# A change to a kernel

A Trainium2 kernel in Tile. Each change is traced through the code before it is run; then its result is given, and at the end why.

## The inputs

From the reference program:

~~~python
kernel_name = 'mk_conv_seq_d4_conv_nchw192_388dd7'
~~~

The reference program's inputs, by name, type and shape:

~~~text
x: float32 [4, 192, 64, 64]
L0_conv_ln_g: float32 [192]
L0_conv_ln_b: float32 [192]
L0_conv_m1_in_w: float32 [768, 192]
L0_conv_m1_conv_w: float32 [384, 4]
L0_conv_m1_conv_b: float32 [384]
L0_conv_m1_x_w: float32 [44, 384]
L0_conv_m1_dt_w: float32 [384, 12]
L0_conv_m1_dt_b: float32 [384]
L0_conv_m1_A_log: float32 [384, 16]
L0_conv_m1_D: float32 [384]
L0_conv_m1_out_w: float32 [192, 384]
L0_conv_m2_in_w: float32 [768, 192]
L0_conv_m2_conv_w: float32 [384, 4]
L0_conv_m2_conv_b: float32 [384]
L0_conv_m2_x_w: float32 [44, 384]
L0_conv_m2_dt_w: float32 [384, 12]
L0_conv_m2_dt_b: float32 [384]
L0_conv_m2_A_log: float32 [384, 16]
L0_conv_m2_D: float32 [384]
L0_conv_m2_out_w: float32 [192, 384]
L1_conv_ln1_g: float32 [192]
L1_conv_ln1_b: float32 [192]
L1_conv_in_proj_w: float32 [768, 192]
L1_conv_conv1d_w: float32 [384, 1, 3]
L1_conv_conv1d_b: float32 [384]
L1_conv_x_proj_w: float32 [44, 384]
L1_conv_dt_proj_w: float32 [384, 12]
L1_conv_dt_proj_b: float32 [384]
L1_conv_A_log: float32 [384, 16]
L1_conv_Dskip: float32 [384]
L1_conv_out_proj_w: float32 [192, 384]
L1_conv_dw_w: float32 [192, 1, 3, 3]
L1_conv_bn_g: float32 [192]
L1_conv_bn_b: float32 [192]
L1_conv_bn_mean: float32 [192]
L1_conv_bn_var: float32 [192]
L1_conv_ln2_g: float32 [192]
L1_conv_ln2_b: float32 [192]
L1_conv_mlp_w1: float32 [768, 192]
L1_conv_mlp_b1: float32 [768]
L1_conv_mlp_w2: float32 [192, 768]
L1_conv_mlp_b2: float32 [192]
L2_conv_w1: float32 [48, 192]
L2_conv_gamma: float32 [48]
L2_conv_beta: float32 [48]
L2_conv_running_mean: float32 [48]
L2_conv_running_var: float32 [48]
L2_conv_w2: float32 [1728, 48]
L2_conv_b2: float32 [1728]
L2_conv_bias: float32 [192]
L3_conv_norm1_g: float32 [192]
L3_conv_norm1_b: float32 [192]
L3_conv_w_sed: float32 [16, 192, 192]
L3_conv_proj_w: float32 [192, 192]
L3_conv_proj_b: float32 [192]
L3_conv_norm2_g: float32 [192]
L3_conv_norm2_b: float32 [192]
L3_conv_fc1_w: float32 [192, 768]
L3_conv_fc1_b: float32 [768]
L3_conv_fc2_w: float32 [768, 192]
L3_conv_fc2_b: float32 [192]
~~~

## The kernel

This version passes the check below. Parts that the changes do not touch are left out, as marked.

~~~python
from collections import deque
from contextlib import ExitStack
import numpy as np
import concourse.bacc as bacc
import concourse.bass as bass
import concourse.tile as tile
from concourse import mybir
from concourse._compat import with_exitstack
from concourse.bass_utils import run_bass_kernel_spmd
from concourse.masks import make_identity
F32 = mybir.dt.float32
AF = mybir.ActivationFunctionType
ALU = mybir.AluOpType
AX = mybir.AxisListType
PSUM = bass.MemoryType.PSUM
DRAM = bass.MemoryType.DRAM
NB = 4
C = 192
CP = 96
HW = 64
L = HW * HW
DI = 384
ND = DI // 128
NS = 16
RK = 12
HID = 768
NH = HID // 128
T = 512
NT = L // T
NQ = 12
# ... lines 31 to 34 left out
class Pack:
    def __init__(self, parts):
        self.parts, self.arrays, self.at, self.width = parts, [], {}, 0
    def add(self, name, a):
        shape = a.shape[1:]
        n = int(np.prod(shape))
        assert a.shape[0] == self.parts
        self.at[name] = (self.width, shape)
        self.arrays.append(a.reshape(self.parts, n))
        self.width += n
# ... lines 45 to 48 left out
        for name, (at, shape) in self.at.items():
# ... lines 50 to 59 left out
def sedenion_signs():
# ... lines 61 to 65 left out
    def mult(a, b):
# ... lines 67 to 70 left out
        a1, a2, b1, b2 = a[:h], a[h:], b[:h], b[h:]
        return np.concatenate(
            [mult(a1, b1) - mult(conj(b2), a2), mult(b2, a1) + mult(a2, conj(b1))]
        )
    eye = np.eye(16)
    return [[int(mult(eye[i], eye[i ^ k])[k]) for k in range(16)] for i in range(16)]
class Background:
    def __init__(self):
        self.queue = deque()
    def add(self, gen):
        self.queue.append(gen)
    def step(self):
        while self.queue:
            try:
                next(self.queue[0])
                return
            except StopIteration:
                self.queue.popleft()
# ... lines 89 to 139 stand in the diff
        nc.vector.memset(self.eps, EPS)
        self.minus_half = const.tile([128, T // 128], F32, name="minus_half")
# ... lines 142 to 161 stand in the diff
                    var[:, q : q + 1],
                    sq[:, k, bass.ts(q, 128)],
                    self.mean_w[:, 0:1],
# ... lines 165 to 176 stand in the diff
                rs[:, q : q + 1].to_broadcast([128, CP]),
                self.ident,
# ... lines 179 to 217 stand in the diff
                    h[:, m, :],
# ... lines 219 to 228 stand in the diff
        self.mean_w = const.tile([CP, CP], F32, name="mean_w")
        nc.vector.memset(self.mean_w, 1.0 / C)
        self.eps = const.tile([128, 1], F32, name="eps")
        nc.vector.memset(self.eps, EPS)
        self.ident = const.tile([128, 128], F32, name="ident")
        make_identity(nc, self.ident)
    def run(self, x, g, b, out):
        nc = self.nc
        nq = T // 128
        mean = self.psum.tile([CP, T], F32, name="mean", tag="mm")
        for k in range(2):
            nc.tensor.matmul(mean, self.mean_w, x[:, k, :], start=(k == 0), stop=(k == 1))
        d = self.work.tile([CP, 2, T], F32, name="ln_d", bufs=1)
        nc.vector.tensor_tensor(d, x, mean.unsqueeze(1).broadcast_to([CP, 2, T]), ALU.subtract)
# ... lines 243 to 245 left out
        var = self.psum.tile([128, nq], F32, name="var", tag="mm")
# ... lines 247 to 255 left out
        rs = self.work.tile([128, nq], F32, name="ln_rs", bufs=2)
        nc.scalar.activation(rs, var, AF.Sqrt, bias=self.eps)
        nc.vector.reciprocal(rs, rs)
        yield
        rb = self.psum.tile([CP, T], F32, name="rb", tag="mm")
# ... lines 261 to 274 left out
class Mlp:
    def __init__(self, nc, work, psum, w1, b1, w2):
        self.nc, self.work, self.psum, self.w1, self.b1, self.w2 = nc, work, psum, w1, b1, w2
    def run(self, x, last):
        nc = self.nc
        h = self.work.tile([128, NH, T], F32, name="hid", tag="wide", bufs=1)
        for m in range(NH):
            ps = self.psum.tile([128, T], F32, name="ps_h", tag="mm")
# ... lines 283 to 289 left out
        for k in range(2):
            ps = self.psum.tile([CP, T], F32, name="ps_o", tag="mm")
            for m in range(NH):
                nc.tensor.matmul(
                    ps,
                    self.w2[:, m, bass.ts(k, CP)],
                    h[:, m, :],
                    start=(m == 0),
                    stop=(m == NH - 1),
                )
            last(k, ps)
            yield
class Expand:
    def __init__(self, nc, const, spread_ap, gather_ap):
        self.spread = const.tile([RK + 2 * NS, 4, 128], F32, name="spread")
        nc.sync.dma_start(self.spread, spread_ap)
# ... lines 306 to 315 stand in the diff
        nc.sync.dma_start(t, pack_ap)
        w = pack.views(t)
        self.in_w = const.tile([CP, 2, 2 * DI], F32, name=f"{name}_in_w")
        nc.scalar.dma_start(self.in_w, in_w_ap)
        self.dt_w = const.tile([RK, DI], F32, name=f"{name}_dt_w")
        nc.scalar.dma_start(self.dt_w, dt_w_ap)
        self.conv_b, self.dt_b, self.D = w["conv_b"], w["dt_b"], w["D"]
        self.x_w, self.out_w = w["x_w"], w["out_w"]
        self.A = const.tile([128, NQ, 4], F32, name=f"{name}_A")
        nc.scalar.activation(self.A, w["A_log"], AF.Exp)
        nc.vector.tensor_scalar_mul(self.A, self.A, -1.0)
        self.conv = const.tile([128, ND, taps, 128], F32, name=f"{name}_conv")
        for d in range(ND):
            for j in range(taps):
                nc.vector.tensor_scalar_mul(
                    self.conv[:, d, j, :], ident, w["conv_w"][:, d, j : j + 1]
# ... lines 332 to 395 stand in the diff
                for j in range(4):
# ... lines 397 to 413 stand in the diff
        for r, n in zip(u["rows"], ("dtE", "dtxE")):
            t = self.work.tile([128, 4, T], F32, name=n, bufs=2)
            nc.sync.dma_start(
                t,
                r[bass.ts(pair, 64), :]
                .rearrange("(dd j) t -> dd (j t)", j=4)
                .unsqueeze(1)
                .broadcast_to([16, 8, 4 * T]),
            )
            u[pair].append(t)
    def spread(self, u, o):
        B = u["B", o] = self.psum_a.tile([128, T], F32, name=f"B{o}", bufs=1)
        self.nc.tensor.matmul(B, self.ex.spread[:, o, :], u["dbl"], start=True, stop=True)
# ... lines 427 to 439 left out
    def step(self, u, k, j):
        h = u["h", k]
        self.nc.vector.tensor_tensor_scan(
            h[:, j, :],
            u.pop(("dA", k, j)),
            h[:, j, :],
            self.state[:, k, j : j + 1],
            ALU.mult,
            ALU.add,
        )
# ... lines 450 to 455 left out
    def sum(self, u, k):
        i, h = k % 4, u.pop(("h", k))
        if i == 0:
            u["ys"] = self.psum_y.tile([128, T], F32, name="y")
        for j in range(4):
            self.nc.tensor.matmul(
                u["ys"][32 * j : 32 * j + 32, :],
                self.ex.gather[:, i // 2, :],
                h[:, j, :],
                start=(i == 0),
                stop=(i == 3),
            )
    def skip(self, u, c):
        if c == 0:
            u["y"] = self.work.tile([128, ND, T], F32, name=f"{self.name}_y", bufs=1)
        self.nc.vector.scalar_tensor_tensor(
# ... lines 472 to 497 stand in the diff
        m.product(u, 0)
        for i in range(self.AHEAD):
            m.decay(u, 0, i)
        for i in range(n + 16):
            if i < n:
# ... lines 503 to 517 stand in the diff
        _, _, first, before, after = self.units[i // (4 * NQ)]
        if k == j == 0:
            if first:
                self.nc.vector.memset(m.state, 0.0)
# ... lines 522 to 528 stand in the diff
            m2.decay(u2, k2, j2)
        m.step(u, k, j)
# ... lines 531 to 548 stand in the diff
    with ExitStack() as ctx:
        const = ctx.enter_context(tc.tile_pool(name="l0_const", bufs=1))
        work = ctx.enter_context(tc.tile_pool(name="l0_work", bufs=2))
        dram = ctx.enter_context(tc.tile_pool(name="l0_dram", bufs=3, space=DRAM))
        psum = ctx.enter_context(tc.tile_pool(name="l0_mm", bufs=2, space=PSUM))
        psum_y = ctx.enter_context(tc.tile_pool(name="l0_y", bufs=1, space=PSUM))
        psum_a = ctx.enter_context(tc.tile_pool(name="l0_a", bufs=1, space=PSUM))
        ident = const.tile([128, 128], F32, name="ident")
        make_identity(nc, ident)
        minus_half = const.tile([128, nq], F32, name="minus_half")
        nc.vector.memset(minus_half, -0.5)
        gb = const.tile([128, 2, C], F32, name="gb")
# ... lines 561 to 571 stand in the diff
            xt = u["x"] = work.tile([128, nq, C], F32, name="xt", bufs=2)
            rows = x[u["b"], bass.ts(u["t"], T), :]
            nc.sync.dma_start(xt, rows.rearrange("(q p) c -> p q c", p=128))
        def norm(u):
            xt = u["x"]
            stats = work.tile([128, nq, 6], F32, name="stats")
# ... lines 578 to 588 stand in the diff
            for q in range(nq):
                nc.gpsimd.tensor_scalar(
                    xs[:, q, :],
                    xt[:, q, :],
                    mv[:, q, 0:1],
                    rs[:, q : q + 1],
# ... lines 595 to 623 stand in the diff
                            ps,
                            u[i]["y"][:, d, bass.ts(q, 128)],
                            mambas[i].out_w[:, d, :],
# ... lines 627 to 668 stand in the diff
    with ExitStack() as ctx:
        const = ctx.enter_context(tc.tile_pool(name="l1_const", bufs=1))
        work = ctx.enter_context(tc.tile_pool(name="l1_work", bufs=2))
        dram = ctx.enter_context(tc.tile_pool(name="l1_dram", bufs=3, space=DRAM))
        psum = ctx.enter_context(tc.tile_pool(name="l1_mm", bufs=2, space=PSUM))
        psum_y = ctx.enter_context(tc.tile_pool(name="l1_y", bufs=1, space=PSUM))
        psum_a = ctx.enter_context(tc.tile_pool(name="l1_a", bufs=1, space=PSUM))
        t96 = const.tile([CP, p96.width], F32, name="t96")
        nc.sync.dma_start(t96, p96_ap)
        w = p96.views(t96)
# ... lines 679 to 691 stand in the diff
        nc.vector.reciprocal(bn_s, bn_s)
        nc.vector.tensor_tensor(bn_s, bn_s, w["bn_g"], ALU.mult)
        nc.vector.tensor_tensor(bn_t, bn_s, w["bn_mean"], ALU.mult)
        nc.vector.tensor_tensor(bn_t, w["bn_b"], bn_t, ALU.subtract)
        dw = const.tile([CP, 2, 9, CP], F32, name="dw")
        for k in range(2):
            for j in range(9):
                nc.vector.tensor_scalar_mul(
# ... lines 700 to 726 stand in the diff
                        mamba.out_w[:, d, bass.ts(k, CP)],
                        u["m"]["y"][:, d, :],
# ... lines 729 to 819 stand in the diff
    with ExitStack() as ctx:
        const = ctx.enter_context(tc.tile_pool(name="l2_const", bufs=1))
        work = ctx.enter_context(tc.tile_pool(name="l2_work", bufs=2))
        psum = ctx.enter_context(tc.tile_pool(name="l2_mm", bufs=4, space=PSUM))
# ... lines 824 to 830 left out
        t48 = const.tile([C // 4, p48.width], F32, name="t48")
        nc.scalar.dma_start(t48, p48_ap)
        w |= p48.views(t48)
        ln = Norm(nc, const, work, psum)
        mlp = Mlp(nc, work, psum, w["fc1_w"], w["fc1_b"], w["fc2_w"])
        bn_s = const.tile([C // 4, 1], F32, name="bn_s")
        bn_t = const.tile([C // 4, 1], F32, name="bn_t")
# ... lines 838 to 840 left out
        nc.vector.tensor_tensor(bn_t, bn_s, w["mean"], ALU.mult)
# ... lines 842 to 846 left out
        def load(b):
            img = work.tile([CP, 2, HW + 1, HW + 2], F32, name="img", bufs=1)
            nc.gpsimd.memset(img[:, :, 0, :], 0.0)
            nc.gpsimd.memset(img[:, :, 1:, 0:1], 0.0)
            nc.gpsimd.memset(img[:, :, 1:, HW + 1 : HW + 2], 0.0)
            for k in range(2):
                nc.sync.dma_start(
                    img[:, k, 1:, 1 : HW + 1],
                    x[b, bass.ts(k, CP), :].rearrange("p (r c) -> p r c", c=HW),
                )
            return img
# ... lines 858 to 920 left out
        def post(b, q, xw, y, outs):
# ... lines 922 to 939 left out
            xn = work.tile([CP, 2, T], F32, name="xn2", bufs=1)
# ... lines 941 to 945 left out
            def last(k, ps):
                for h in range(2):
                    nc.vector.scalar_tensor_tensor(
                        o[:, k, :, j0 + h :: WIN],
                        grid(ps[:, bass.ts(h, NWIN)]),
                        w["fc2_b"][:, k : k + 1],
                        grid(x3[:, k, bass.ts(h, NWIN)]),
                        ALU.add,
                        ALU.add,
                    )
# ... lines 956 to 962 left out
        img = load(0)
        for b in range(NB):
            xw = conv(img)
            if b + 1 < NB:
                img = load(b + 1)
            xn = work.tile([CP, 2, L], F32, name="xn", bufs=1)
# ... lines 969 to 973 left out
            for q in range(NPOS // 2):
                y = product(xn, q, background)
                background.drain()
                background.add(post(b, q, xw, y, outs))
            background.drain()
@with_exitstack
def program(ctx, tc, aps, packs, out):
    dram = ctx.enter_context(tc.tile_pool(name="images", bufs=1, space=DRAM))
    x1 = dram.tile([NB, L * C], F32, name="x1")
    x2 = dram.tile([NB, C, L], F32, name="x2")
# ... lines 984 to 1117 left out
~~~

## The check

Each version is built for the chip and then run in the instruction-level simulator with its race detector on. The run must end, and the outputs must be finite and agree with the reference within bounds. A version can fail by a data race, a semaphore race, a deadlock, NaN or inf, wrong values, a read of memory that it has not written, or a refusal by the build. The simulator fills memory that was never written with NaN and refuses most reads of bytes that still belong to an earlier tile. Tile gives a tile its slot at its first write; tiles of one tag take their slots in the order in which the code first writes them, while other ready work may be reordered; a deadlock over slots is found when the kernel is built. The race detector takes semaphore waits and drains, with what follows from them, as order. Queue order serves between TensorE's matmuls and transposes, except in the row-tile case below; on another engine it does not order a compute instruction's write after an earlier compute instruction's read, whatever the distance. It also counts as data races, when nothing orders them, two engines on one PSUM bank and 32-partition quadrant, reads included; two matmuls from different row tiles of one tiling mode into one bank and quadrant; and two Pool instructions in which different Q7 cores both read or both write the same 16 partitions, the cores being counted from each operand's start partition. A wait on an engine's compute instruction covers its earlier compute instructions. Most reads of SBUF or PSUM bytes last written under another tensor's name are refused, padding included.

## Change 1, to the kernel above

~~~diff
--- before.py
+++ after.py
@@ -89,51 +89,90 @@
     def drain(self):
         while self.queue:
             self.step()
+class Piece:
+    def __init__(self, pe=0.0, wait=0, after=(), burst=False, bank=False, lock=False):
+        self.pe, self.wait, self.after, self.burst = pe, wait, after, burst
+        self.bank, self.lock = bank, lock
 class Behind:
-    def __init__(self):
-        self.queue, self.after, self.left, self.burst = deque(), [], 0, False
-    def add(self, gen, n, urgent=False):
-        self.left += n
-        if urgent:
-            self.queue.appendleft([gen, n])
-            self.burst = False
-        else:
-            self.queue.append([gen, n])
-    def later(self, fn):
-        self.after.append(fn)
-    def flush(self):
-        while self.after:
-            fns, self.after = self.after, []
-            for fn in fns:
+    TILE = 1.85
+    BANKS = 2
+    def __init__(self, psum, lanes=3):
+        self.psum = psum
+        self.lanes = [deque() for _ in range(lanes)]
+        self.says = [None] * lanes
+        self.ready = [0] * lanes
+        self.now, self.held, self.budget, self.pending = 0, 0, 0.0, []
+        self.locked = False
+    def add(self, lane, gen, said=None):
+        self.lanes[lane].append((gen, said or Piece(1.7, bank=True)))
+    def bank(self, shape, name):
+        self.held += 1
+        return self.psum.tile(shape, F32, name=name, tag="mm")
+    def later(self, fn, tiles=2, bank=True):
+        done = [False]
+        self.pending.append((self.now + tiles, fn, done, bank))
+        return done
+    def issue(self, everything=False):
+        keep = []
+        for entry in self.pending:
+            due, fn, done, bank = entry
+            if everything or due <= self.now:
                 fn()
-    def step(self, at_edge):
-        if not self.queue:
-            self.flush()
-            return False
-        if self.burst and not at_edge:
-            self.flush()
-            return False
-        self.burst = False
-        self.flush()
-        entry = self.queue[0]
+                done[0] = True
+                self.held -= bank
+            else:
+                keep.append(entry)
+        self.pending = keep
+    def try_lane(self, n, edge, force=False):
+        lane = self.lanes[n]
+        if not lane:
+            return None
+        if self.says[n] is None:
+            self.says[n] = lane[0][1]
+            self.ready[n] = self.now + self.says[n].wait
+        p = self.says[n]
+        if not all(h[0] for h in p.after) or (p.bank and self.held >= self.BANKS):
+            return None
+        if p.lock and self.locked:
+            return None
+        if not force and (self.now < self.ready[n] or (p.burst and not edge)):
+            return None
+        self.locked |= p.lock
         try:
-            said = next(entry[0])
+            said = next(lane[0][0])
+            self.says[n] = said
+            self.ready[n] = self.now + said.wait
         except StopIteration:
-            self.queue.popleft()
-            self.left -= entry[1]
-            return True
-        if entry[1] > 0:
-            entry[1] -= 1
-            self.left -= 1
-        self.burst = said == "burst"
-        return True
+            lane.popleft()
+            self.says[n] = None
+        return p
+    def tick(self, edge):
+        self.now += 1
+        self.issue()
+        self.budget = min(self.budget + self.TILE, self.TILE)
+        n = 0
+        while self.budget > 0 and n < len(self.lanes):
+            p = self.try_lane(n, edge)
+            if p is None:
+                n += 1
+                continue
+            self.budget -= p.pe
+            if p.burst:
+                edge = False
+            if p.pe:
+                n = 0
+    def force(self, until):
+        while not until():
+            self.now += 1
+            self.issue(True)
+            if not any(self.try_lane(n, True, True) for n in range(len(self.lanes))):
+                assert until() or self.pending, "stuck"
     def drain(self):
-        while self.queue or self.after:
-            self.step(True)
+        self.force(lambda: not any(self.lanes) and not self.pending)
 class NormT:
-    N = 9
-    def __init__(self, nc, const, work, psum, behind):
-        self.nc, self.work, self.psum, self.behind = nc, work, psum, behind
+    FIRST = dict(pe=1.7, bank=True)
+    def __init__(self, nc, const, work, behind):
+        self.nc, self.work, self.behind = nc, work, behind
         self.mean_w = const.tile([CP, CP], F32, name="mean_w")
         nc.vector.memset(self.mean_w, 1.0 / C)
         self.eps = const.tile([128, 1], F32, name="eps")
@@ -142,20 +181,24 @@
         nc.vector.memset(self.minus_half, -0.5)
         self.ident = const.tile([128, 128], F32, name="ident")
         make_identity(nc, self.ident)
-    def run(self, x, g, b, out):
-        nc = self.nc
+    def run(self, x, g, b, out, which):
+        nc, behind = self.nc, self.behind
         nq = T // 128
-        mean = self.psum.tile([CP, T], F32, name="mean", tag="mm")
+        mean = behind.bank([CP, T], "mean")
         for k in range(2):
             nc.tensor.matmul(mean, self.mean_w, x[:, k, :], start=(k == 0), stop=(k == 1))
-        yield
-        d = self.work.tile([CP, 2, T], F32, name="ln_d", bufs=1)
-        nc.vector.tensor_tensor(d, x, mean.unsqueeze(1).broadcast_to([CP, 2, T]), ALU.subtract)
-        yield
+        d = self.work.tile([CP, 2, T], F32, name="ln_d", tag=f"ln_d{which}", bufs=1)
+        h = behind.later(
+            lambda: nc.vector.tensor_tensor(
+                d, x, mean.unsqueeze(1).broadcast_to([CP, 2, T]), ALU.subtract
+            ),
+            3,
+        )
+        yield Piece(after=[h], wait=4)
         sq = out
         nc.scalar.activation(sq, d, AF.Square)
-        yield
-        var = self.psum.tile([128, nq], F32, name="var", tag="mm")
+        yield Piece(2.5, wait=2, bank=True)
+        var = behind.bank([128, nq], "var")
         for q in range(nq):
             for k in range(2):
                 nc.tensor.matmul(
@@ -165,12 +208,13 @@
                     start=(k == 0),
                     stop=(k == 1),
                 )
-        yield
         rs = self.work.tile([128, nq], F32, name="ln_rs", bufs=2)
-        nc.scalar.activation(rs, var, AF.Identity, bias=self.eps)
-        nc.gpsimd.tensor_tensor(rs, rs, self.minus_half, ALU.pow)
-        yield
-        rb = self.psum.tile([CP, T], F32, name="rb", tag="mm")
+        def power():
+            nc.scalar.activation(rs, var, AF.Identity, bias=self.eps)
+            nc.gpsimd.tensor_tensor(rs, rs, self.minus_half, ALU.pow)
+        h = behind.later(power)
+        yield Piece(1.3, after=[h], wait=5, bank=True)
+        rb = behind.bank([CP, T], "rb")
         for q in range(nq):
             nc.tensor.matmul(
                 rb[:, bass.ts(q, 128)],
@@ -179,39 +223,48 @@
                 start=True,
                 stop=True,
             )
-        yield
-        nc.vector.tensor_tensor(d, d, rb.unsqueeze(1).broadcast_to([CP, 2, T]), ALU.mult)
-        yield
+        h = behind.later(
+            lambda: nc.vector.tensor_tensor(
+                d, d, rb.unsqueeze(1).broadcast_to([CP, 2, T]), ALU.mult
+            ),
+            3,
+        )
+        yield Piece(after=[h], wait=4)
         for k in range(2):
             nc.scalar.activation(
                 out[:, k, :], d[:, k, :], AF.Identity, scale=g[:, k : k + 1], bias=b[:, k : k + 1]
             )
-        yield
 class MlpT:
-    N = 12
-    def __init__(self, nc, work, psum, w1, b1, w2, behind):
-        self.nc, self.work, self.psum, self.w1, self.b1, self.w2 = nc, work, psum, w1, b1, w2
+    def __init__(self, nc, work, w1, b1, w2, behind):
+        self.nc, self.work, self.w1, self.b1, self.w2 = nc, work, w1, b1, w2
         self.behind = behind
     def run(self, x, last):
-        nc = self.nc
-        h = self.work.tile([128, NH, T], F32, name="hid", tag="wide", bufs=1)
+        nc, behind = self.nc, self.behind
+        made = []
         for m in range(NH):
-            ps = self.psum.tile([128, T], F32, name="ps_h", tag="mm")
+            yield Piece(1.7, bank=True, wait=0 if m else 2, lock=m == 0)
+            if m == 0:
+                h = self.work.tile([128, NH, T], F32, name="hid", tag="wide", bufs=1)
+            ps = behind.bank([128, T], "ps_h")
             for k in range(2):
                 nc.tensor.matmul(
                     ps, self.w1[:, k, bass.ts(m, 128)], x[:, k, :], start=(k == 0), stop=(k == 1)
                 )
-            self.behind.later(
-                lambda m=m, ps=ps: nc.scalar.activation(
-                    h[:, m, :], ps, AF.Identity, bias=self.b1[:, m : m + 1]
+            made.append(
+                behind.later(
+                    lambda m=m, ps=ps: nc.scalar.activation(
+                        h[:, m, :], ps, AF.Identity, bias=self.b1[:, m : m + 1]
+                    )
                 )
             )
-            yield "burst" if m == NH - 1 else None
+        yield Piece(after=made, burst=True)
         nc.scalar.activation(h, h, AF.Gelu)
-        yield
         for k in range(2):
-            ps = self.psum.tile([CP, T], F32, name="ps_o", tag="mm")
             for m in range(NH):
+                if m % 2 == 0:
+                    yield Piece(1.7, bank=m == 0, wait=0 if m or k else 2)
+                if m == 0:
+                    ps = behind.bank([CP, T], "ps_o")
                 nc.tensor.matmul(
                     ps,
                     self.w2[:, m, bass.ts(k, CP)],
@@ -219,10 +272,9 @@
                     start=(m == 0),
                     stop=(m == NH - 1),
                 )
-                if m == 2:
-                    yield
-            self.behind.later(lambda k=k, ps=ps: last(k, ps))
-            yield
+            h_last = behind.later(lambda k=k, ps=ps: last(k, ps), 3)
+        behind.locked = False
+        yield Piece(after=[h_last])
 class Norm:
     def __init__(self, nc, const, work, psum):
         self.nc, self.work, self.psum = nc, work, psum
@@ -306,10 +358,10 @@
         self.gather = const.tile([128, 2, 32], F32, name="gather")
         nc.sync.dma_start(self.gather, gather_ap)
 class Mamba:
-    def __init__(self, nc, name, taps, ins, const, work, psum, psum_y, psum_a, dram, ident, ex, behind):
-        self.behind = behind
+    def __init__(self, nc, name, taps, ins, const, work, psum_y, psum_a, dram, ident, ex, behind):
+        self.behind, self.y_free = behind, True
         self.nc, self.name, self.taps, self.ex = nc, name, taps, ex
-        self.work, self.psum, self.psum_y, self.psum_a = work, psum, psum_y, psum_a
+        self.work, self.psum_y, self.psum_a = work, psum_y, psum_a
         self.dram = dram
         pack, pack_ap, in_w_ap, dt_w_ap = ins
         t = const.tile([128, pack.width], F32, name=f"{name}_pack")
@@ -332,64 +384,72 @@
                 )
         self.halo = const.tile([128, ND, taps - 1], F32, name=f"{name}_halo")
         self.state = const.tile([128, NQ, 4], F32, name=f"{name}_state")
-    N = 24
     def front(self, xn, first, u):
-        nc, K, later = self.nc, self.taps, self.behind.later
+        nc, K, behind = self.nc, self.taps, self.behind
         raw = self.work.tile([128, ND, K - 1 + T], F32, name="raw", bufs=1)
         if first:
             nc.gpsimd.memset(self.halo, 0.0)
         nc.gpsimd.tensor_copy(raw[:, :, 0 : K - 1], self.halo)
-        z = u["z"] = self.work.tile([128, ND, T], F32, name="z", bufs=2)
+        made = []
         for e in range(2 * ND):
-            ps = self.psum.tile([128, T], F32, name="ps_in", tag="mm")
+            yield Piece(1.7, bank=True, after=u["free"] if e >= ND else ())
+            if e == ND:
+                z = u["z"] = self.work.tile([128, ND, T], F32, name="z", bufs=2)
+            ps = behind.bank([128, T], "ps_in")
             for k in range(2):
                 nc.tensor.matmul(
                     ps, self.in_w[:, k, bass.ts(e, 128)], xn[:, k, :], start=(k == 0), stop=(k == 1)
                 )
             to = raw[:, e, K - 1 :] if e < ND else z[:, e - ND, :]
-            later(lambda to=to, ps=ps: nc.scalar.copy(to, ps))
-            yield
-        nc.gpsimd.tensor_copy(self.halo, raw[:, :, T:])
+            made.append(behind.later(lambda to=to, ps=ps: nc.scalar.copy(to, ps)))
         xc = u["xc"] = self.work.tile([128, ND, T], F32, name="xc", bufs=2)
+        halves = []
         for d in range(ND):
-            ps = self.psum.tile([128, T], F32, name="ps_conv", tag="mm")
             for j in range(K):
+                if j % 2 == 0:
+                    yield Piece(1.7 if j < K - 1 else 0.85, bank=j == 0, after=made[:ND])
+                if j == 0:
+                    ps = behind.bank([128, T], "ps_conv")
                 nc.tensor.matmul(
                     ps, self.conv[:, d, j, :], raw[:, d, j : j + T], start=(j == 0), stop=(j == K - 1)
                 )
-                if j == 1:
-                    yield
-            later(
-                lambda d=d, ps=ps: nc.scalar.activation(
-                    xc[:, d, :], ps, AF.Identity, bias=self.conv_b[:, d : d + 1]
+            halves.append(
+                behind.later(
+                    lambda d=d, ps=ps: nc.scalar.activation(
+                        xc[:, d, :], ps, AF.Identity, bias=self.conv_b[:, d : d + 1]
+                    )
                 )
             )
-            yield "burst" if d == ND - 1 else None
+        nc.gpsimd.tensor_copy(self.halo, raw[:, :, T:])
+        yield Piece(after=halves, burst=True)
         nc.scalar.activation(xc, xc, AF.Silu)
-        nc.scalar.activation(z, z, AF.Silu)
-        yield
-        ps = self.psum.tile([RK + 2 * NS, T], F32, name="ps_x", tag="mm")
+        yield Piece(2.6, bank=True, wait=2)
+        ps = behind.bank([RK + 2 * NS, T], "ps_x")
         for d in range(ND):
             nc.tensor.matmul(ps, self.x_w[:, d, :], xc[:, d, :], start=(d == 0), stop=(d == ND - 1))
         dbl = u["dbl"] = self.work.tile([RK + 2 * NS, T], F32, name="dbl", bufs=2)
-        later(lambda ps=ps: nc.scalar.copy(dbl, ps))
-        yield
-        both = self.work.tile([128, 2, ND, T], F32, name="dt_dtx", tag="wide", bufs=1)
-        dt, dtx = both[:, 0], both[:, 1]
+        h = behind.later(lambda ps=ps: nc.scalar.copy(dbl, ps))
+        halves = []
         for d in range(ND):
-            ps = self.psum.tile([128, T], F32, name="ps_dt", tag="mm")
+            yield Piece(0.85, bank=True, after=[h], wait=0 if d else 3, lock=d == 0)
+            if d == 0:
+                both = self.work.tile([128, 2, ND, T], F32, name="dt_dtx", tag="wide", bufs=1)
+                dt, dtx = both[:, 0], both[:, 1]
+            ps = behind.bank([128, T], "ps_dt")
             nc.tensor.matmul(ps, self.dt_w[:, bass.ts(d, 128)], dbl[:RK, :], start=True, stop=True)
-            later(
-                lambda d=d, ps=ps: nc.scalar.activation(
-                    dt[:, d, :], ps, AF.Identity, bias=self.dt_b[:, d : d + 1]
+            halves.append(
+                behind.later(
+                    lambda d=d, ps=ps: nc.scalar.activation(
+                        dt[:, d, :], ps, AF.Identity, bias=self.dt_b[:, d : d + 1]
+                    )
                 )
             )
-            yield "burst" if d == ND - 1 else None
+        yield Piece(after=halves, burst=True)
         nc.scalar.activation(dt, dt, AF.Softplus)
         nc.gpsimd.tensor_tensor(dtx, dt, xc, ALU.mult)
-        yield
         rows = []
         for i, v in enumerate((dt, dtx)):
+            yield Piece(wait=1 + i)
             r = self.dram.tile([DI, T], F32, name=("r_dt", "r_dtx")[i], bufs=3)
             to = r.rearrange("(c q dd j) t -> q j dd c t", c=ND, q=2, j=4)
             for q in range(2):
@@ -397,17 +457,20 @@
                     p = 32 * j + 16 * q
                     nc.sync.dma_start(to[q, j], v[p : p + 16])
             rows.append(r)
-            yield
+        behind.locked = False
         u["C"] = []
         for o in range(2):
-            ps = self.psum.tile([128, T], F32, name="ps_C", tag="mm")
+            yield Piece(0.85, bank=True)
+            ps = behind.bank([128, T], "ps_C")
             nc.tensor.matmul(ps, self.ex.spread[:, 2 + o, :], dbl, start=True, stop=True)
             Cs = self.work.tile([128, T], F32, name=f"C{o}", bufs=2)
-            later(lambda Cs=Cs, ps=ps: nc.scalar.copy(Cs, ps))
+            h = behind.later(lambda Cs=Cs, ps=ps: nc.scalar.copy(Cs, ps))
             u["C"].append(Cs)
-            yield
+        yield Piece(after=[h])
         u["rows"] = rows
-        yield
+        yield Piece(burst=True)
+        nc.scalar.activation(z, z, AF.Silu)
+        u["silu"] = True
     def load(self, u, pair):
         nc = self.nc
         u[pair] = []
@@ -472,26 +535,26 @@
             u["y"][:, c, :], u["xc"][:, c, :], self.D[:, c : c + 1], u["ys"], ALU.mult, ALU.add
         )
     def gate(self, u, c):
+        assert u["silu"]
         y = u["y"][:, c, :]
         self.nc.gpsimd.tensor_tensor(y, y, u["z"][:, c, :], ALU.mult)
 class Scans:
     AHEAD = 2
-    def __init__(self, nc, units, behind, until):
-        self.nc, self.units, self.behind, self.until = nc, units, behind, until
-        self.due, self.credit = {}, 0
+    def __init__(self, nc, units, behind):
+        self.nc, self.units, self.behind = nc, units, behind
+        self.due = {}
+        for n, unit in enumerate(units):
+            unit[1]["gated"] = [False]
+            unit[1]["free"] = [units[n - 2][1]["gated"]] if n > 1 else []
     def at(self, i, fn):
         self.due.setdefault(i, []).append(fn)
     def tile(self, i):
         n, r = divmod(i, 4 * NQ)
         return self.units[n][0], self.units[n][1], r // 4, r % 4
-    def ready(self, u):
-        while "rows" not in u:
-            self.behind.step(True)
-        self.behind.flush()
     def run(self):
         n = len(self.units) * 4 * NQ
         m, u, _, _ = self.tile(0)
-        self.ready(u)
+        self.behind.force(lambda: "rows" in u)
         for o in range(2):
             m.spread(u, o)
         m.load(u, 0)
@@ -503,15 +566,7 @@
                 self.step(i, n)
             for fn in self.due.pop(i, []):
                 fn()
-            if i < n:
-                r = i % (4 * NQ)
-                edge = (i + self.AHEAD) % 4 == 3
-                want = self.credit + self.behind.left / max(1, self.until(r) - r)
-                while want >= 1:
-                    if not self.behind.step(edge):
-                        break
-                    want -= 1
-                self.credit = min(want, 2)
+            self.behind.tick((i + self.AHEAD) % 4 == 3)
         assert not self.due
     def step(self, i, n):
         m, u, k, j = self.tile(i)
@@ -522,7 +577,7 @@
             before()
         if j == 0 and k % 2 == 0 and i + 8 < n:
             m2, u2, k2, _ = self.tile(i + 8)
-            self.ready(u2)
+            self.behind.force(lambda: "rows" in u2)
             m2.load(u2, k2 // 2)
         if i + self.AHEAD < n:
             m2, u2, k2, j2 = self.tile(i + self.AHEAD)
@@ -531,18 +586,30 @@
         if j == 1 and k >= NQ - 2 and i + 8 < n:
             m2, u2, _, _ = self.tile(i + 8)
             m2.spread(u2, k - (NQ - 2))
+            self.behind.budget -= 0.85
         if j == 3:
             m.read(u, k)
             if i + 1 < n:
                 m2, u2, k2, _ = self.tile(i + 1)
                 m2.product(u2, k2)
-            self.at(i + 3, lambda: m.sum(u, k))
+            self.at(i + 4, lambda: self.sum(m, u, k))
             if k % 4 == 3:
                 c = k // 4
-                self.at(i + 5, lambda: m.skip(u, c))
-                self.at(i + 7, lambda: m.gate(u, c))
+                self.at(i + 6, lambda: self.skip(m, u, c))
+                self.at(i + 8, lambda: m.gate(u, c))
                 if c == ND - 1:
-                    self.at(i + 7, after)
+                    self.at(i + 8, lambda: self.gated(u, after))
+    def gated(self, u, after):
+        u["gated"][0] = True
+        after()
+    def skip(self, m, u, c):
+        if c == 0:
+            self.behind.force(lambda: m.y_free)
+            m.y_free = False
+        m.skip(u, c)
+    def sum(self, m, u, k):
+        m.sum(u, k)
+        self.behind.budget -= 1.06
 def two_mambas(tc, x, g, b, m_ins, ex_aps, out):
     nc = tc.nc
     nq = T // 128
@@ -561,11 +628,9 @@
         nc.sync.dma_start(gb[:, 0, :], g.to_broadcast([128, C]))
         nc.sync.dma_start(gb[:, 1, :], b.to_broadcast([128, C]))
         ex = Expand(nc, const, *ex_aps)
-        behind = Behind()
+        behind = Behind(psum)
         mambas = [
-            Mamba(
-                nc, f"m{i}", 4, m_ins[i], const, work, psum, psum_y, psum_a, dram, ident, ex, behind
-            )
+            Mamba(nc, f"m{i}", 4, m_ins[i], const, work, psum_y, psum_a, dram, ident, ex, behind)
             for i in range(2)
         ]
         def load(u):
@@ -578,11 +643,11 @@
             mv = work.tile([128, nq, 2], F32, name="mv")
             rs = work.tile([128, nq], F32, name="rs")
             for q in range(nq):
+                if q == 2:
+                    yield Piece(wait=1)
                 nc.vector.bn_stats(stats[:, q, :], xt[:, q, :])
                 nc.vector.bn_aggr(mv[:, q, :], stats[:, q, :])
-                if q == 1:
-                    yield
-            yield
+            yield Piece(wait=1)
             nc.gpsimd.tensor_scalar(rs, mv[:, :, 1], EPS, None, ALU.add)
             nc.gpsimd.tensor_tensor(rs, rs, minus_half, ALU.pow)
             xs = u["xs"] = work.tile([128, nq, C], F32, name="xs", bufs=2)
@@ -595,29 +660,31 @@
                     ALU.subtract,
                     ALU.mult,
                 )
-            yield
+            yield Piece(wait=3)
             for i, op in ((0, ALU.mult), (1, ALU.add)):
                 nc.gpsimd.tensor_tensor(
                     xs, xs, gb[:, i, :].unsqueeze(1).broadcast_to([128, nq, C]), op
                 )
-            yield
             xT = u["xT"] = work.tile([CP, 2, T], F32, name="xT", bufs=2)
             for k in range(2):
-                ps = psum.tile([CP, T], F32, name="ps_t", tag="mm")
+                yield Piece(1.1, bank=True, wait=0 if k else 5)
+                ps = behind.bank([CP, T], "ps_t")
                 for q in range(nq):
                     nc.tensor.transpose(
                         ps[:, bass.ts(q, 128)], xs[:, q, bass.ts(k, CP)], ident
                     )
-                behind.later(lambda k=k, ps=ps: nc.scalar.copy(xT[:, k, :], ps))
-                yield
+                h = behind.later(lambda k=k, ps=ps: nc.scalar.copy(xT[:, k, :], ps))
+            yield Piece(after=[h], wait=3)
         def front(u, i):
             if i == 0:
                 yield from norm(u)
             yield from mambas[i].front(u["xT"], u["t"] == 0, u[i])
         def back(u):
             o = work.tile([128, nq, C], F32, name="o", bufs=2)
+            made = []
             for q in range(nq):
-                ps = psum.tile([128, C], F32, name="ps_out", tag="mm")
+                yield Piece(2.5, bank=True, wait=0 if q else 3)
+                ps = behind.bank([128, C], "ps_out")
                 for i in range(2):
                     for d in range(ND):
                         nc.tensor.matmul(
@@ -627,42 +694,43 @@
                             start=(i == 0 and d == 0),
                             stop=(i == 1 and d == ND - 1),
                         )
-                behind.later(
-                    lambda q=q, ps=ps: nc.vector.tensor_tensor(
-                        o[:, q, :], ps, u["xs"][:, q, :], ALU.add
-                    )
-                )
-                yield
+                made.append(
+                    behind.later(
+                        lambda q=q, ps=ps: nc.vector.tensor_tensor(
+                            o[:, q, :], ps, u["xs"][:, q, :], ALU.add
+                        ),
+                        3,
+                    )
+                )
+            mambas[0].y_free = mambas[1].y_free = True
+            yield Piece(after=made)
             rows = out[u["b"], bass.ts(u["t"], T), :]
-            behind.later(
-                lambda: nc.sync.dma_start(rows.rearrange("(q p) c -> p q c", p=128), o)
-            )
-            yield
+            nc.sync.dma_start(rows.rearrange("(q p) c -> p q c", p=128), o)
         units = [{"b": bi, "t": t, 0: {}, 1: {}} for bi in range(NB) for t in range(NT)]
         stream = []
         for n, u in enumerate(units):
-            after = units[n + 1] if n + 1 < len(units) else None
-            def before(u=u, after=after, i=0):
+            following = units[n + 1] if n + 1 < len(units) else None
+            def before(i, u=u, following=following):
                 if i == 0:
-                    behind.add(front(u, 1), mambas[1].N)
-                    if after:
-                        load(after)
-                elif after:
-                    behind.add(front(after, 0), mambas[0].N + 6)
+                    behind.add(1, front(u, 1), Piece(bank=False))
+                    if following:
+                        load(following)
+                elif following:
+                    behind.add(1, front(following, 0), Piece(bank=False))
             for i in range(2):
                 stream.append(
                     (
                         mambas[i],
                         u[i],
                         u["t"] == 0,
-                        lambda i=i, before=before: before(i=i),
-                        (lambda u=u: behind.add(back(u), 5, urgent=True)) if i else (lambda: None),
+                        lambda i=i, before=before: before(i),
+                        (lambda u=u: behind.add(0, back(u), Piece())) if i else (lambda: None),
                     )
                 )
         with tc.manual_schedule():
             load(units[0])
-            behind.add(front(units[0], 0), 0)
-            Scans(nc, stream, behind, lambda r: 42).run()
+            behind.add(1, front(units[0], 0), Piece())
+            Scans(nc, stream, behind).run()
             behind.drain()
 def mamba_block(tc, x, p96, p96_ap, p128, p128_ap, m_in, ex_aps, out):
     nc = tc.nc
@@ -679,13 +747,13 @@
         t128 = const.tile([128, p128.width], F32, name="t128")
         nc.scalar.dma_start(t128, p128_ap)
         w |= p128.views(t128)
-        behind = Behind()
-        ln = NormT(nc, const, work, psum, behind)
+        behind = Behind(psum)
+        ln = NormT(nc, const, work, behind)
         ex = Expand(nc, const, *ex_aps)
         mamba = Mamba(
-            nc, "m", 3, m_in, const, work, psum, psum_y, psum_a, dram, ln.ident, ex, behind
+            nc, "m", 3, m_in, const, work, psum_y, psum_a, dram, ln.ident, ex, behind
         )
-        mlp = MlpT(nc, work, psum, w["w1"], w["b1"], w["w2"], behind)
+        mlp = MlpT(nc, work, w["w1"], w["b1"], w["w2"], behind)
         bn_s = const.tile([CP, 2], F32, name="bn_s")
         bn_t = const.tile([CP, 2], F32, name="bn_t")
         nc.scalar.activation(bn_s, w["bn_var"], AF.Sqrt, bias=ln.eps[:CP, :])
@@ -700,27 +768,33 @@
                     dw[:, k, j, :], ln.ident[:CP, :CP], w["dw"][:, k, j : j + 1]
                 )
         rows = T // HW
-        images = {}
+        strips = {}
         def load(u):
-            u["x"] = work.tile([CP, 2, T], F32, name="x", bufs=2)
+            u["x"] = work.tile([CP, 2, T], F32, name="x", bufs=3)
             nc.sync.dma_start(
                 u["x"], x[u["b"], :, bass.ts(u["t"], T)].rearrange("(k p) t -> p k t", p=CP)
             )
         def front(u):
             xn = work.tile([CP, 2, T], F32, name="xn", bufs=1)
-            yield from ln.run(u["x"], w["ln1_g"], w["ln1_b"], xn)
+            yield from ln.run(u["x"], w["ln1_g"], w["ln1_b"], xn, 1)
+            yield Piece(wait=2)
             yield from mamba.front(xn, u["t"] == 0, u["m"])
         def back(u):
-            if u["t"] == 0:
-                img = images[u["b"]] = work.tile([CP, 2, HW + 2, HW + 2], F32, name="img", bufs=1)
-                nc.gpsimd.memset(img[:, :, 0, :], 0.0)
-                nc.gpsimd.memset(img[:, :, HW + 1, :], 0.0)
-                nc.gpsimd.memset(img[:, :, 1 : HW + 1, 0:1], 0.0)
-                nc.gpsimd.memset(img[:, :, 1 : HW + 1, HW + 1 : HW + 2], 0.0)
-            img = images[u["b"]]
-            r = 1 + u["t"] * rows
-            for k in range(2):
-                ps = psum.tile([CP, T], F32, name="ps_out", tag="mm")
+            b, t = u["b"], u["t"]
+            s = strips[b, t] = work.tile([CP, 2, rows + 2, HW + 2], F32, name="strip", bufs=3)
+            above = strips.get((b, t - 1))
+            inside = slice(1, HW + 1)
+            nc.gpsimd.memset(s[:, :, :, 0 : HW + 2 : HW + 1], 0.0)
+            if t == 0:
+                nc.gpsimd.memset(s[:, :, 0, inside], 0.0)
+            else:
+                nc.gpsimd.tensor_copy(s[:, :, 0, inside], above[:, :, rows, inside])
+            if t == NT - 1:
+                nc.gpsimd.memset(s[:, :, rows + 1, inside], 0.0)
+            made = []
+            for k in range(2):
+                yield Piece(2.6, bank=True, wait=0 if k else 3)
+                ps = behind.bank([CP, T], "ps_out")
                 for d in range(ND):
                     nc.tensor.matmul(
                         ps,
@@ -729,91 +803,94 @@
                         start=(d == 0),
                         stop=(d == ND - 1),
                     )
-                behind.later(
-                    lambda k=k, ps=ps: nc.vector.tensor_tensor(
-                        img[:, k, r : r + rows, 1 : HW + 1],
-                        ps.rearrange("p (r c) -> p r c", c=HW),
-                        u["x"][:, k, :].rearrange("p (r c) -> p r c", c=HW),
-                        ALU.add,
-                    )
-                )
-                yield
+                made.append(
+                    behind.later(
+                        lambda k=k, ps=ps: nc.vector.tensor_tensor(
+                            s[:, k, 1 : rows + 1, inside],
+                            ps.rearrange("p (r c) -> p r c", c=HW),
+                            u["x"][:, k, :].rearrange("p (r c) -> p r c", c=HW),
+                            ALU.add,
+                        ),
+                        3,
+                    )
+                )
+            mamba.y_free = True
+            yield Piece(after=made)
+            if t:
+                nc.gpsimd.tensor_copy(above[:, :, rows + 1, inside], s[:, :, 1, inside])
             if u["next"]:
-                behind.later(lambda: load(u["next"]))
-            yield
+                load(u["next"])
+            u["done"][0] = True
         def tail(b, t):
-            img = images[b]
-            r = t * rows
+            s = strips[b, t]
             x2 = work.tile([CP, 2, T], F32, name="x2", bufs=1)
-            for k in range(2):
-                ps = psum.tile([CP, T], F32, name="ps_dw", tag="mm")
+            made = []
+            for k in range(2):
                 for j in range(9):
+                    if j % 3 == 0 and (j or k):
+                        yield Piece(2.6, bank=j == 0)
+                    if j == 0:
+                        ps = behind.bank([CP, T], "ps_dw")
                     dy, dx = divmod(j, 3)
                     nc.tensor.matmul(
                         ps,
                         dw[:, k, j, :],
-                        img[:, k, r + dy : r + dy + rows, dx : dx + HW],
+                        s[:, k, dy : dy + rows, dx : dx + HW],
                         start=(j == 0),
                         stop=(j == 8),
                     )
-                    if j % 3 == 2 and j < 8:
-                        yield
-                behind.later(
-                    lambda k=k, ps=ps: nc.scalar.activation(
-                        x2[:, k, :],
-                        ps,
-                        AF.Identity,
-                        scale=bn_s[:, k : k + 1],
-                        bias=bn_t[:, k : k + 1],
-                    )
-                )
-                yield "burst" if k else None
+                made.append(
+                    behind.later(
+                        lambda k=k, ps=ps: nc.scalar.activation(
+                            x2[:, k, :],
+                            ps,
+                            AF.Identity,
+                            scale=bn_s[:, k : k + 1],
+                            bias=bn_t[:, k : k + 1],
+                        )
+                    )
+                )
+            yield Piece(after=made, burst=True)
             nc.scalar.activation(x2, x2, AF.Gelu)
+            yield Piece(wait=2)
             for k in range(2):
                 xk = x2[:, k, :].rearrange("p (r c) -> p r c", c=HW)
                 nc.gpsimd.tensor_tensor(
-                    xk, xk, img[:, k, r + 1 : r + 1 + rows, 1 : HW + 1], ALU.add
-                )
-            yield
-            xn = work.tile([CP, 2, T], F32, name="xn2", tag="xn", bufs=1)
-            yield from ln.run(x2, w["ln2_g"], w["ln2_b"], xn)
+                    xk, xk, s[:, k, 1 : rows + 1, 1 : HW + 1], ALU.add
+                )
+            yield Piece(1.7, bank=True, wait=4)
+            xn = work.tile([CP, 2, T], F32, name="xn2", tag="xn2", bufs=1)
+            yield from ln.run(x2, w["ln2_g"], w["ln2_b"], xn, 2)
             def last(k, ps):
                 nc.vector.scalar_tensor_tensor(
                     x2[:, k, :], ps, w["b2"][:, k : k + 1], x2[:, k, :], ALU.add, ALU.add
                 )
             yield from mlp.run(xn, last)
-            behind.later(
-                lambda: nc.sync.dma_start(
-                    out[b, :, bass.ts(t, T)].rearrange("(k p) t -> p k t", p=CP), x2
-                )
+            nc.sync.dma_start(
+                out[b, :, bass.ts(t, T)].rearrange("(k p) t -> p k t", p=CP), x2
             )
-            yield
-        units = [{"b": bi, "t": t, "m": {}} for bi in range(NB) for t in range(NT)]
+            units[b * NT + t]["past"][0] = True
+        units = [{"b": bi, "t": t, "m": {}, "done": [False], "past": [False]} for bi in range(NB) for t in range(NT)]
         for n, u in enumerate(units):
-            u["next"] = units[n + 2] if n + 2 < len(units) else None
+            u["next"] = units[n + 3] if n + 3 < len(units) else None
+        def before(n):
+            if n + 1 < len(units):
+                behind.add(1, front(units[n + 1]))
         def after(n):
             u = units[n]
             b, t = u["b"], u["t"]
-            if t == 0:
-                behind.drain()
-            behind.add(back(u), 3, urgent=True)
-            if u["next"]:
-                behind.add(front(u["next"]), ln.N + mamba.N)
-            if t:
-                behind.add(tail(b, t - 1), 8 + ln.N + mlp.N)
-            if t == NT - 1:
-                behind.add(tail(b, t), 8 + ln.N + mlp.N)
+            behind.add(0, back(u), Piece(after=[units[n - 3]["past"]] if n > 2 else ()))
+            for t2 in ([t - 1] if t else []) + ([t] if t == NT - 1 else []):
+                behind.add(2, tail(b, t2), Piece(2.6, bank=True, after=[u["done"]], wait=2))
         stream = [
-            (mamba, u["m"], u["t"] == 0, lambda: None, lambda n=n: after(n))
+            (mamba, u["m"], u["t"] == 0, lambda n=n: before(n), lambda n=n: after(n))
             for n, u in enumerate(units)
         ]
         with tc.manual_schedule():
-            load(units[0])
-            load(units[1])
-            behind.add(front(units[0]), 0)
-            behind.drain()
-            behind.add(front(units[1]), ln.N + mamba.N)
-            Scans(nc, stream, behind, lambda r: 8 if r < 8 else 54).run()
+            for u in units[:3]:
+                load(u)
+            behind.add(1, front(units[0]))
+            Scans(nc, stream, behind).run()
             behind.drain()
 def conv_and_windows(tc, x, p96, p96_ap, p128, p128_ap, p48, p48_ap, out):
     nc = tc.nc
~~~

### Trace

1. Diff, in order.
- `Piece` and the new `Behind`: three lanes, a bank count `held` against `BANKS = 2`, deferred calls, and a lock for the one-slot tag "wide".
- `NormT`: banks through `behind.bank`; `ln_d` split into tags `ln_d1` and `ln_d2`.
- `MlpT`: `hid` under the lock.
- `Mamba.front`: the z half waits on `u["free"]`, the z Silu moves to the end, `rows` is set earlier.
- `Scans`: `gated`, `free`, `y_free`; sum at i+4, skip at i+6, gate at i+8 (formerly 3, 5, 7).
- `two_mambas`: lanes 0 and 1.
- `mamba_block`: `img` becomes `strip` (3 slots), `x` has 3 slots, `xn2` its own tag; flags `done` and `past`.

2. Do bank requests fit the two "mm" slots? Each `behind.bank` adds one to `held`, and the matching `later` subtracts one after emitting the evacuation. In turn: mean/subtract, var/`power`, rb/multiply, ps_h, ps_o, ps_in, ps_conv, ps_x, ps_dt, ps_C, ps_t, ps_out, ps_dw. Each has exactly one deferred reader. The piece before each carries `bank=True`: ps_conv and ps_o at their first index, ps_dw at j = 0, and the mean of `tail` through `yield Piece(1.7, bank=True, wait=4)`. The first mean of `front` uses the default `Piece(1.7, bank=True)`. So a third bank is first written only after an earlier bank's reader was emitted.

3. Can `force` get stuck? Other blocks remain.
- Lock: taken by `front` at d = 0 and cleared after the row DMAs, or taken by the MLP at m = 0 and cleared after its last matmul. The holder waits on nothing outside its lane except deferred calls.
- `free`: tested before the lock is taken. Unit n+1 needs unit n-1 gated, which happens at r = 7 of unit n; the force for `rows` comes at r = 40.
- `past`: back(n) needs tail(n-3), added by after(n-2) (or by after(n-3) at an image's end). That tail waits on `done` of n-2 or n-3, set by a back earlier in lane 0. No cycle.

4. Does "wide" ever have two live tiles? `hid` is first written in a deferred activation, under the lock; `behind.locked = False` follows its last matmul. `dt_dtx` is likewise written under the lock, and its last readers are the 16 row DMAs emitted before the clear. The next owner's first write is therefore emitted after the last read.

5. Strips. One is 2·10·66·4 = 5280 bytes; three are 15840 against 34848 for the old image. Added: one x slot (4096), one `ln_d` (4096), `xn2` (4096). Printed space falls by 6720 bytes.
- Unit 0: the memset of columns `0 : HW + 2 : HW + 1` covers 0 and 65 in all ten rows; row 0 is zeroed inside; rows 1 to 8 come from PSUM plus x.
- Unit 1: its row 0 copies `above[:, :, rows, inside]`, row 8 of strip 0, already written because back(0) ended with `Piece(after=made)`. Then `above[:, :, rows + 1, inside]` gets row 1 of strip 1.
- tail(0) starts only after `done` of unit 1, so row 9 exists.
- Unit 7 zeroes row 9 itself, and its tail waits for its own `done`. Unit 8 has t = 0 and reads no earlier strip.
- Taps: dy up to 2 gives rows 2 to 9, dx up to 2 gives columns 2 to 65. Every byte read is written under the name `strip`.
- Slot reuse: back(3) writes strip 3 after `past` of unit 0, when the residual add has been emitted.

6. Is `u["x"]` there when `front(units[n+1])` starts? Units 0 to 2 are preloaded; back(n) loads n+3, so front(n+1) needs back(n-2) finished. The skip at r = 21 of unit n-1 forces that back through its matmuls. Its last piece needs only deferred adds due in 3 ticks, sits in lane 0, costs no PE budget and has about 27 ticks left. The slot it refills held x(n), whose last reader is the add in `made`.

7. y. `skip` forces `y_free` before the first write for c = 0, and `back` sets it after emitting its last matmul. In `two_mambas` back(n) is added at r = 7 of the next mamba-0 unit and the forced skip comes at r = 21. `gate` needs `u["silu"]`; its piece follows `rows` by one burst piece, and edges arrive every 4 ticks, while the first gate is at r = 23. The copies into z are emitted long before, since later banks in that lane needed their slots.

8. xc, dbl, C0 and C1 have two slots each. front(n+1) fills xc only after unit n-1 is gated, hence after its skip; dbl and C follow xc. In `two_mambas` xs(n+1) takes the slot of xs(n-1), whose reader back(n-1) was forced during mamba 0 of unit n. `ln_rs` has two slots and one user in each of lanes 1 and 2.

9. Later sum. With read(k) at i, product(k+1) also runs at step i, and product(k+2) at step i+4. Formerly sum(k) ran at the end of i+3, before product(k+2). Now `self.at(i + 4, ...)` runs after `self.step`, so product(k+2) precedes sum(k). If `product` allocates h, three h tiles overlap; with two slots product(k+2) would have to wait for sum(k), which is traced after it. The h allocation is among the lines left out, so the count is unknown and no failure follows from printed lines. The PSUM y tile is safe: skip at i+6, next group's sum at i+8.

10. Operand rules. New Pool operations are memsets and copies on SBUF strips starting at partition 0, so one core serves the same partitions in each; no PSUM operand reaches Pool, which the Trainium skill's PSUM page forbids. The matmul output is 512 fp32, one bank. The ScalarE and VectorE PSUM reads are the earlier ones, deferred, on whole tiles that Tile orders by semaphores.

11. Forecast: the slot, lock and strip orders close. The riskiest new access is the tail's read of row 9, closed by `after=[u["done"]]`. The remaining doubt is a slot deadlock over h from the sum at i+4, which rests on an unprinted slot count. A pass is the likelier result.

Verdict before the run: it passes the check (chance of passing: 66 in 100).

### Result

The version passed the check.

## Why change 1 passed

A near version deadlocked:

~~~text
DeadlockException: Deadlock detected!
Tile dtE_1140 (needed by I-1141, InstDMACopy from kernel.py::469) is waiting for a slot of tag 'dtE' (without tag= or offset=, a tile's tag is its name) of pool 'l0_work' (bufs=2); all of that tag's slots are held by dtE_1008, dtE_1059.
Tile z_1068 (needed by I-1104, InstTensorCopy from kernel.py::396) is waiting for a slot of tag 'z' (without tag= or offset=, a tile's tag is its name) of pool 'l0_work' (bufs=2); all of that tag's slots are held by z_299, z_765.
Tile ps_in_1112 (needed by I-1113, InstMatmult from kernel.py::392) is waiting for a slot of tag 'mm' of pool 'l0_mm' (bufs=2); all of that tag's slots are held by ps_in_1086, ps_in_1105.
[cut]
~~~

From that version to this one (the hunks that bear on the fault; 18 others are left out):

~~~diff
--- before.py
+++ after.py
@@ -384,8 +391,9 @@
             nc.gpsimd.memset(self.halo, 0.0)
         nc.gpsimd.tensor_copy(raw[:, :, 0 : K - 1], self.halo)
-        z = u["z"] = self.work.tile([128, ND, T], F32, name="z", bufs=2)
         made = []
         for e in range(2 * ND):
-            yield Piece(1.7, bank=True)
+            yield Piece(1.7, bank=True, after=u["free"] if e >= ND else ())
+            if e == ND:
+                z = u["z"] = self.work.tile([128, ND, T], F32, name="z", bufs=2)
             ps = behind.bank([128, T], "ps_in")
             for k in range(2):
@@ -534,4 +544,7 @@
         self.nc, self.units, self.behind = nc, units, behind
         self.due = {}
+        for n, unit in enumerate(units):
+            unit[1]["gated"] = [False]
+            unit[1]["free"] = [units[n - 2][1]["gated"]] if n > 1 else []
     def at(self, i, fn):
         self.due.setdefault(i, []).append(fn)
@@ -583,8 +596,16 @@
             if k % 4 == 3:
                 c = k // 4
-                self.at(i + 6, lambda: m.skip(u, c))
+                self.at(i + 6, lambda: self.skip(m, u, c))
                 self.at(i + 8, lambda: m.gate(u, c))
                 if c == ND - 1:
-                    self.at(i + 8, after)
+                    self.at(i + 8, lambda: self.gated(u, after))
+    def gated(self, u, after):
+        u["gated"][0] = True
+        after()
+    def skip(self, m, u, c):
+        if c == 0:
+            self.behind.force(lambda: m.y_free)
+            m.y_free = False
+        m.skip(u, c)
     def sum(self, m, u, k):
         m.sum(u, k)
~~~

The tightest place is tag `z` in `two_mambas`: both mambas share `l0_work`, and the tag has two slots. `before` queues the next unit's `front` at r = 0 of unit n. The last gate of unit n-1, which reads its `z`, comes only at 47 + 8 = 55, that is r = 7 of unit n. Without a guard, the copies into the new `z` can be issued before that gate.

The near version shows the result: `z_1068` waits while `z_299` and `z_765` hold both slots. The waiting copy likely leaves its `ps_in` bank unreleased. Both `mm` slots are held by `ps_in` tiles, and matmul I-1113 waits for a third. Likely the cycle closes through ScalarE: the decay for r = 7 stands behind the waiting copy, its scan waits for it, and on GpSimd the freeing gate stands behind the `read` that needs that scan. The `dtE` wait is likely a consequence.

This version yields `Piece(1.7, bank=True, after=u["free"] if e >= ND else ())`. `free` holds the `gated` flag of unit n-2, which `gated()` sets right after the last gate is issued. `try_lane` tests `after` even under `force`, so a z copy is issued only after that gate. Moving the `z` tile() call alone would not help, since a slot is given at first write. The rule comes from the code and the message. The build found the deadlock, so nothing reached a chip.

The trace in hindsight. The forecast was right. Step 3 came closest to the deciding line: it placed the gate at r = 7 and found that `free` cannot get stuck. It did not say that `free` guards z's two slots, and step 8's slot list omits z.

False steps:
- Step 1, "`rows` is set earlier": `u["rows"] = rows` still follows the C loop, now after an added `yield Piece(after=[h])`; only z's Silu moved behind it.
- Step 6, "The slot it refills held x(n)": the back under discussion is back(n-2), which loads x(n+1) into the slot of x(n-2).

Step 9 rested on left-out lines. The pass settles its doubt: the later `sum` causes no deadlock over h in this build. Its slot count remains unprinted.

To carry over. When work for a later unit is interleaved ahead under a manual schedule, check for each two-slot tag that the last reader of the tile two units back is issued before the new tile's first write, and that the guard also holds on the forced path.
